# Two-layer transformer with causal attention and routed experts

A Trainium2 kernel in raw Bass, and a series of changes to it. Each change is traced through the code, then its result is given.

The kernel runs in stages (`stage_project`, `stage_attention`, `stage_output`, `stage_experts`, `stage_second`, `stage_store`); each gives the engines it uses their own programs, ordered by semaphores. `route` picks the top experts per token, gives every pick a row of a scratch tensor whose rows are grouped by expert in tiles of 128, and writes each tile's expert into `tile_e`. `stage_experts` then streams the tiles: sync loads a tile into one of `U` = 4 `xs` slots, PE transposes it and multiplies by that expert's `w1` and `w2`, ScalarE and VectorE evacuate PSUM, and sync stores the result. `rolled` runs each engine's `tick` with static ticks first, a hardware loop of four ticks per trip, and static ticks for the tail, so PE works on tiles `j`, `j - 1`, `j - 2` and `j - 3` in one tick. GpSimd finally gathers each token's rows by `slot`, and VectorE adds them, weighted, to `m.x`.

## The inputs

The reference program's inputs, by name, type and shape:

~~~text
L0_attn_hidden_states: float32 [1, 2048, 256]
L0_attn_w_qkv: float32 [768, 256]
L0_attn_w_o: float32 [256, 256]
L0_ffn_Wg: float32 [16, 256]
L0_ffn_balance_bias: float32 [16]
L0_ffn_W1: float32 [16, 256, 128]
L0_ffn_W2: float32 [16, 128, 256]
L1_attn_W: float32 [256, 768]
L1_attn_b: float32 [768]
L1_ffn_w_router: float32 [256, 16]
L1_ffn_we1: float32 [16, 256, 128]
L1_ffn_we3: float32 [16, 256, 128]
L1_ffn_we2: float32 [16, 128, 256]
L1_ffn_ws1: float32 [256, 512]
L1_ffn_ws3: float32 [256, 512]
L1_ffn_ws2: float32 [512, 256]
~~~

## The kernel

This version passes the check below. Parts that the changes do not touch are left out, as marked.

~~~python
from contextlib import ExitStack
import concourse.bass as bass
from concourse import mybir
ALU = mybir.AluOpType
ACT = mybir.ActivationFunctionType
F32 = mybir.dt.float32
BF16 = mybir.dt.bfloat16
I32 = mybir.dt.int32
U32 = mybir.dt.uint32
AX_X = mybir.AxisListType.X
P = 128
S = 2048
D = 256
T = S // P
KH = D // P
CH = 512
C = S // CH
TC = CH // P
NH = 16
HD = D // NH
HG = 4
NG = NH // HG
E = 16
HID = 128
HS = 512
TOP0, TOP1 = 2, 4
NT0 = S * TOP0 // P + E - 1
NT1 = S * TOP1 // P + E - 1
EPAD = 8
EPS = 1e-5
NEG = -1e30
PARTS = 3
Q_PART = [0, 0, 0, 1, 1, 2]
K_PART = [0, 1, 2, 0, 1, 0]
TERMS = len(Q_PART)
KROWS = TERMS * HD
MDMA = PARTS
MROWS = KROWS + PARTS
class Steps:
    def __init__(self, eng, sem):
        self.eng, self.sem, self.n = eng, sem, 0
    def __call__(self, instruction):
        instruction.then_inc(self.sem, 1)
        self.n += 1
    def sync(self):
        self.eng.wait_ge(self.sem, self.n)
    def then(self, instruction):
        self(instruction)
        self.sync()
class Memory:
    def __init__(self, nc, ctx):
        self.nc, self.ctx = nc, ctx
    def sb(self, name, shape, dt=F32):
        return self.ctx.enter_context(self.nc.sbuf_tensor(name, shape, dt))
    def ps(self, name, shape, dt=F32):
        return self.ctx.enter_context(self.nc.psum_tensor(name, shape, dt))
    def sem(self, name):
        return self.ctx.enter_context(self.nc.semaphore(name))
    def scratch(self, name, shape, dt=F32):
        return self.nc.dram_tensor(name, shape, dt, kind="Internal").ap()
def norm_chunk(dve, step, x, xn, stat, c, std_wanted, std_ready):
    mv, var, std, tmp = stat["mv"], stat["var"], stat["std"], stat["tmp"]
    tiles = range(c * TC, (c + 1) * TC)
    cs = slice(c * TC, (c + 1) * TC)
    for i in tiles:
        step(dve.bn_stats(stat["bn"][:, i, :], x[:, i, :]))
    step.sync()
    for i in tiles:
        step(dve.bn_aggr(mv[:, i, :], stat["bn"][:, i, :]))
    step.sync()
    dve.tensor_scalar(var[:, cs], mv[:, cs, 1], EPS, None, ALU.add).then_inc(std_wanted, 1)
    dve.wait_ge(std_wanted, c + 1)
    dve.wait_ge(std_ready, c + 1)
# ... lines 74 to 77 left out
    step.then(dve.tensor_tensor(std[:, cs], std[:, cs], tmp[:, cs], ALU.mult))
    for i in tiles:
        step(dve.tensor_scalar(xn[:, i, 0:D], x[:, i, :], mv[:, i, 0:1], std[:, i:i + 1],
                               ALU.subtract, ALU.mult))
def route(dve, step, r, scores, top, tiles, eps, factor, masks_ready, ranks_ready, slots_ready):
# ... lines 83 to 99 left out
    if eps:
        step.then(dve.tensor_scalar(r["sum"][:, :], r["sum"][:, :], eps, None, ALU.add))
    step.then(dve.reciprocal(r["sum"][:, :], r["sum"][:, :]))
    step(dve.scalar_tensor_tensor(r["weight"][:, :, 0:top], best[:, :, 0:top], factor,
# ... lines 104 to 107 left out
    step.then(dve.tensor_tensor_scan(before[:, :, :].rearrange("p e i -> p (e i)"),
                                     r["within"][:, :], count[:, :, :].rearrange("p e i -> p (e i)"),
                                     0.0, ALU.mult, ALU.add))
    step.then(dve.tensor_scalar(total[:, :], before[:, :, T - 1], float(P - 1), None, ALU.add))
    step.then(dve.tensor_copy(r["total_i"][:, :], total[:, :]))
    step.then(dve.tensor_scalar(r["total_i"][:, :], r["total_i"][:, :], 7, None, ALU.arith_shift_right))
    step.then(dve.tensor_copy(total[:, :], r["total_i"][:, :]))
    step.then(dve.tensor_tensor_scan(r["end"][:, :], r["ones_e"][:, :], total[:, :], 0.0, ALU.mult, ALU.add))
    step.then(dve.tensor_tensor(total[:, :], r["end"][:, :], total[:, :], ALU.subtract))
    step.then(dve.tensor_scalar(total[:, :], total[:, :], float(P), None, ALU.mult))
    step.then(dve.tensor_tensor(before[:, :, :], before[:, :, :], count[:, :, :], ALU.subtract))
    step.then(dve.tensor_tensor(before[:, :, :], before[:, :, :],
                                total[:, :].unsqueeze(2).to_broadcast([P, E, T]), ALU.add))
    step.then(dve.tensor_tensor(count[:, :, :], r["ps_rank"].rearrange("p (i e) -> p e i", e=E),
                                before[:, :, :], ALU.add))
    for k in range(top):
        step.then(dve.tensor_tensor(r["any"][:, :, :], r["hot"][:, k, :, :],
                                    count[:, :, :].rearrange("p e i -> p i e"), ALU.mult))
        step.then(dve.tensor_reduce(r["slotf"][:, k, :], r["any"][:, :, :], AX_X, ALU.add))
    dve.tensor_copy(r["slot"][:, 0:top, :], r["slotf"][:, 0:top, :]).then_inc(slots_ready, 1)
    step.then(dve.tensor_tensor(r["ended"][:, 0:tiles, :], r["end"][0:1, :].unsqueeze(1).to_broadcast([1, tiles, E]),
                                r["iota_t"][0:1, 0:tiles].unsqueeze(2).to_broadcast([1, tiles, E]), ALU.is_le))
    step.then(dve.tensor_reduce(r["tilef"][:, 0:tiles], r["ended"][:, 0:tiles, :], AX_X, ALU.add))
    step.then(dve.tensor_scalar(r["tilef"][:, 0:tiles], r["tilef"][:, 0:tiles], float(E - 1), None, ALU.min))
    dve.tensor_copy(r["tile_e"][:, EPAD:EPAD + tiles], r["tilef"][:, 0:tiles]).then_inc(slots_ready, 1)
def route_ranks(pe, r, masks_ready, ranks_ready):
    pe.wait_ge(masks_ready, 1)
    flat = r["any16"][:, :, :].rearrange("p i e -> p (i e)")
    pe.matmul(r["ps_rank"], r["before16"][:, :], flat, start=True, stop=True)
    pe.matmul(r["ps_count"], r["ones16"][:, :], flat, start=True, stop=True).then_inc(ranks_ready, 1)
def stage_project(nc, m, a):
    with ExitStack() as ctx:
        l = Memory(nc, ctx)
        wqkv = l.sb("wqkv", [P, KH, 3 * D])
        wg = l.sb("wg", [P, KH, E])
        xt = l.sb("xt", [P, KH, S])
        xn = l.sb("xn", [P, T, D])
        parts = l.sb("parts", [P, 2, PARTS, CH], BF16)
        rest = l.sb("rest", [P, 2, CH])
        bias = l.sb("bias", [P, E])
        scores = l.sb("scores", [P, T, E])
        zeros = l.sb("zeros", [P, 2048])
        ps_t = [l.ps(f"ps_t{b}", [P, KH, P]) for b in range(2)]
# ... lines 151 to 155 left out
        r["ps_rank"], r["ps_count"] = ps_r[:, 0, :], ps_r[:, 1, :]
        x_in = [l.sem(f"a_x_in{c}") for c in range(C)]
        w_in = l.sem("a_w_in")
        g_in = l.sem("a_g_in")
# ... lines 160 to 168 left out
        masks_ready, ranks_ready = l.sem("a_masks_ready"), l.sem("a_ranks_ready")
        slots_ready = l.sem("a_slots_ready")
        pool_step, consts = l.sem("a_pool"), l.sem("a_consts")
        cleared, dispatched = l.sem("a_cleared"), l.sem("a_dispatched")
# ... lines 173 to 175 left out
        def _(sp):
            for c in range(C):
                sp.dma_start(m.x[:, c * TC:(c + 1) * TC, :],
                             a["x"][0, c * CH:(c + 1) * CH, :].rearrange("(i p) d -> p i d", p=P)).then_inc(x_in[c], 16)
            sp.wait_ge(zero_ready, 1)
            for buf, tiles in ((m.xd0, NT0), (m.xd1, NT1)):
                flat = buf.rearrange("(p j) d -> p (j d)", p=P)
                for at in range(0, tiles * D, 2048):
                    w = min(2048, tiles * D - at)
                    sp.dma_start(flat[:, at:at + w], zeros[:, 0:w]).then_inc(cleared, 16)
            for n in range(4 * C):
                c, o = n // 4, n % 4
                sp.wait_ge(low_ready, n + 1)
                sp.dma_start(m.qk_parts[:, o * P:(o + 1) * P, c * CH:(c + 1) * CH].rearrange("r p t -> p r t"),
                             parts[:, n % 2, :, :]).then_inc(parts_out[n % 2], 16)
            for b in range(2):
                sp.wait_ge(parts_out[b], 16 * 2 * C)
        @block.gpsimd
        def _(pool):
            step = Steps(pool, pool_step)
            step(pool.memset(zeros[:, :], 0.0))
            pool.memset(m.ident[:, :], 0.0).then_inc(pool_step, 1)
            step.n += 1
            step.sync()
            pool.memset(m.ones_f[:, :], 1.0).then_inc(zero_ready, 1)
            step(pool.affine_select(out=m.ident[:, :], in_=m.ident[:, :], compare_op=ALU.not_equal, fill=1.0,
                                    base=0, pattern=[[-1, P]], channel_multiplier=1))
            step(pool.iota(m.iota_i[:, 0:P], [[1, P]], base=0, channel_multiplier=0))
            pool.wait_ge(zero_ready, 1)
            step(pool.affine_select(out=m.before_f[:, :], in_=m.ones_f[:, :], compare_op=ALU.is_gt, fill=0.0,
                                    base=0, pattern=[[1, P]], channel_multiplier=-1))
            step(pool.affine_select(out=m.within[:, :].rearrange("p (e i) -> p e i", i=T),
                                    in_=m.ones_f[:, 0:1].unsqueeze(2).to_broadcast([P, E, T]),
                                    compare_op=ALU.is_gt, fill=0.0, base=0, pattern=[[0, E], [1, T]],
                                    channel_multiplier=0))
            step(pool.memset(m.v_all[:, :, :, :], 0.0))
            step(pool.memset(m.r["tile_e"][:, :], 0))
            step.sync()
            step(pool.tensor_scalar(m.mask_f[:, :], m.before_f[:, :], NEG, None, ALU.mult))
            step(pool.memset(m.v_all[:, :, :, HD:HD + 1], 1.0))
            step.sync()
            pool.tensor_copy(m.iota_f[:, :], m.iota_i[:, :]).then_inc(consts, 1)
            for n in range(4 * C):
                pool.wait_ge(rest_ready, n + 1)
                pool.tensor_copy(parts[:, n % 2, 1, :], rest[:, n % 2, :]).then_inc(mid_ready, 1)
                pool.wait_ge(mid_ready, n + 1)
                pool.tensor_tensor(parts[:, n % 2, 2, :], rest[:, n % 2, :], parts[:, n % 2, 1, :],
                                   ALU.subtract).then_inc(low_ready, 1)
            pool.wait_ge(cleared, 16 * sum(-(-t * D // 2048) for t in (NT0, NT1)))
            pool.wait_ge(slots_ready, 1)
            for k in range(TOP0):
                for i in range(T):
                    pool.indirect_dma_start(out=m.xd0, out_offset=bass.IndirectOffsetOnAxis(r["slot"][:, k, i:i + 1], 0),
                                            in_=xn[:, i, :], in_offset=None).then_inc(dispatched, 16)
            pool.wait_ge(dispatched, 16 * TOP0 * T)
        @block.scalar
        def _(act):
            act.dma_start(wqkv[:, :, :], a["w_qkv_t"].rearrange("(k p) o -> p k o", p=P)).then_inc(w_in, 16)
            act.dma_start(wg[:, :, :], a["wg_t"].rearrange("(k p) e -> p k e", p=P)).then_inc(g_in, 16)
            act.dma_start(bias[:, :], a["balance_bias"].unsqueeze(0).to_broadcast([P, E])).then_inc(b_in, 16)
            for c in range(C):
                act.wait_ge(std_wanted, c + 1)
                act.activation(stat["std"][:, c * TC:(c + 1) * TC], stat["var"][:, c * TC:(c + 1) * TC],
                               ACT.Sqrt).then_inc(std_ready, 1)
            for c in range(C):
                for i in range(c * TC, (c + 1) * TC):
                    act.wait_ge(t_done, i + 1)
                    act.copy(xt[:, :, i * P:(i + 1) * P], ps_t[i % 2][:, :, :]).then_inc(xt_ready, 1)
                for n in range(4 * c, 4 * c + 4):
                    act.wait_ge(qk_done, n + 1)
                    if n >= 2:
                        act.wait_ge(parts_out[n % 2], 16 * (n // 2))
                    act.copy(parts[:, n % 2, 0, :], ps_qk[n % 2][:, :]).then_inc(high_ready, 1)
            act.wait_ge(logit_ready, 1)
            act.activation(scores[:, :, :], scores[:, :, :], ACT.Exp, scale=-1.0).then_inc(exp_ready, 1)
        @block.vector
        def _(dve):
            step = Steps(dve, step_sem)
            for c in range(C):
                dve.wait_ge(x_in[c], 16)
                norm_chunk(dve, step, m.x, xn, stat, c, std_wanted, std_ready)
                step.sync()
                dve.sem_inc(xn_ready, 1)
                if c == 0:
                    dve.wait_ge(consts, 1)
                    step(dve.tensor_copy(m.ident16[:, :], m.ident[:, :]))
                    step(dve.tensor_copy(m.ones16[:, :], m.ones_f[:, :]))
                    step(dve.tensor_copy(m.before16[:, :], m.before_f[:, :]))
                    step(dve.tensor_copy(m.mask16[:, :], m.mask_f[:, :]))
            for c in range(C):
                for n in range(4 * c, 4 * c + 4):
                    dve.wait_ge(high_ready, n + 1)
                    if n >= 2:
                        dve.wait_ge(low_ready, n - 1)
                    dve.tensor_tensor(rest[:, n % 2, :], ps_qk[n % 2][:, :], parts[:, n % 2, 0, :],
                                      ALU.subtract).then_inc(rest_ready, 1)
                for i in range(c * TC, (c + 1) * TC):
                    dve.wait_ge(v_done, i + 1)
                    dve.tensor_copy(m.v_all[:, i, :, 0:HD],
                                    ps_v[i % 2][:, :].rearrange("p (h d) -> p h d", d=HD)).then_inc(v_copied, 1)
            dve.wait_ge(b_in, 16)
            dve.wait_ge(l_done, T)
            dve.tensor_tensor(scores[:, :, :], ps_l[:, :, :], bias[:, :].unsqueeze(1).to_broadcast([P, T, E]),
                              ALU.add).then_inc(logit_ready, 1)
            dve.wait_ge(exp_ready, 1)
            step.then(dve.tensor_scalar(scores[:, :, :], scores[:, :, :], 1.0, None, ALU.add))
            step.then(dve.reciprocal(scores[:, :, :], scores[:, :, :]))
            route(dve, step, r, scores, TOP0, NT0, 1e-6, 1.0, masks_ready, ranks_ready, slots_ready)
        @block.tensor
        def _(pe):
# ... lines 286 to 317 left out
def common(nc, m):
# ... lines 319 to 321 left out
    m.ones_f = m.sb("ones_f", [P, P])
    m.ones16 = m.sb("ones16", [P, P], BF16)
    m.before_f = m.sb("before_f", [P, P])
    m.before16 = m.sb("before16", [P, P], BF16)
    m.mask_f = m.sb("mask_f", [P, P])
    m.mask16 = m.sb("mask16", [P, P], BF16)
    m.iota_i = m.sb("iota_i", [P, P], I32)
    m.iota_f = m.sb("iota_f", [P, P])
    m.within = m.sb("within", [P, E * T])
    m.stat = {"bn": m.sb("bn", [P, T, 6]), "mv": m.sb("mv", [P, T, 2]), "var": m.sb("var", [P, T]),
              "std": m.sb("std", [P, T]), "tmp": m.sb("ln_tmp", [P, T])}
    m.r = {
        "best": m.sb("best", [P, T, 8]), "arg": m.sb("arg", [P, T, 8], U32), "argf": m.sb("argf", [P, T, 8]),
        "hot": m.sb("hot", [P, TOP1, T, E]), "any": m.sb("any", [P, T, E]), "any16": m.sb("any16", [P, T, E], BF16),
        "sum": m.sb("top_sum", [P, T]), "weight": m.sb("weight", [P, T, TOP1]),
        "count": m.sb("count", [P, E, T]), "before": m.sb("before", [P, E, T]), "total": m.sb("total", [P, E]),
        "total_i": m.sb("total_i", [P, E], I32), "end": m.sb("end", [P, E]),
        "slotf": m.sb("slotf", [P, TOP1, T]), "slot": m.sb("slot", [P, TOP1, T], U32),
        "ended": m.sb("ended", [1, NT1, E]), "tilef": m.sb("tilef", [1, NT1]), "tile_e": m.sb("tile_e", [1, EPAD + NT1 + EPAD], I32),
        "iota_e": m.iota_f[:, 0:E].unsqueeze(1), "iota_t": m.iota_f, "ones_e": m.ones_f[:, 0:E],
        "within": m.within, "before16": m.before16, "ones16": m.ones16,
    }
    m.xd0 = m.scratch("xd0", [NT0 * P, D])
    m.xd1 = m.scratch("xd1", [NT1 * P, D])
    m.yd0 = m.scratch("yd0", [NT0 * P, D])
    m.yd1 = m.scratch("yd1", [NT1 * P, D])
    m.qk_parts = m.scratch("qk_parts", [PARTS, 2 * D, S], BF16)
def attention_plan():
    def exps(g, c):
        return [("exp", g, c, k, pair) for k in range(TC * (c + 1)) for pair in range(HG // 2)]
    def maxes(g, c):
        out = []
        for i in range(TC):
            for j in range(c):
                out += [("max", g, c, [(h, i, j, CH)]) for h in range(HG)]
            w = (i + 1) * P
            per = CH // w
            per = 4 if per >= 4 else 2 if per >= 2 else 1
            out += [("max", g, c, [(h, i, c, w) for h in range(h0, h0 + per)]) for h0 in range(0, HG, per)]
        return out
    def lead(chunks):
        units = []
        for n, (g, c) in enumerate(chunks):
# ... lines 365 to 367 left out
            units += mine
        return units + [("turn", *chunks[-1])]
    plan = lead([(0, 0), (0, 1)])
    for g in range(NG):
        for now, ahead in (([(g, 0), (g, 1)], [(g, 2)]), ([(g, 2)], [(g, 3)]),
                           ([(g, 3)], [(g + 1, 0), (g + 1, 1)] if g + 1 < NG else [])):
            e = [u for gc in now for u in exps(*gc)]
            s = lead(ahead) if ahead else []
            done = 0
            for n, u in enumerate(e):
                plan.append(u)
                upto = min(len(s) - 1, int((n + 1) / (0.85 * len(e)) * (len(s) - 1))) if s else 0
                if n >= 0.92 * len(e) or n == len(e) - 1:
                    upto = len(s)
                plan += s[done:upto]
                done = max(done, upto)
    return plan
def stage_attention(nc, m):
    plan = attention_plan()
# ... lines 387 to 389 left out
    with ExitStack() as ctx:
# ... lines 391 to 393 left out
        NPB = 4
# ... lines 395 to 400 left out
        NSM = 3
# ... lines 402 to 412 left out
        def last_exp(g, c):
            return max(n for n, u in enumerate(exps) if u[1:3] == (g, c)) + 1
        @block.sync
        def _(sp):
            for g in range(NG):
                if g >= 2:
                    sp.wait_ge(pv_done, last_exp(g - 2, C - 1))
                for t in range(TERMS):
                    rows_of = slice(t * HD, (t + 1) * HD)
                    src = m.qk_parts[K_PART[t], D + g * HG * HD:D + (g + 1) * HG * HD, :]
                    sp.dma_start(ks[g % 2][rows_of, :, :],
                                 src.rearrange("(h d) t -> d h t", d=HD)).then_inc(stack_in[g % 2], 16)
                    src = m.qk_parts[Q_PART[t], g * HG * HD:(g + 1) * HG * HD, :]
                    for c in range(C):
                        sp.dma_start(qs[g % 2][rows_of, c, :, :],
                                     src[:, c * CH:(c + 1) * CH].rearrange("(h d) t -> d h t", d=HD)
                                     ).then_inc(stack_in[g % 2], 16)
        @block.gpsimd
        def _(pool):
            for b in range(2):
                pool.memset(ks[b][KROWS:MROWS, :, :], 1.0).then_inc(ones_ready, 1)
            for n, (_, g, c) in enumerate(turns):
                pool.wait_ge(parts_ready, n + 1)
                for r in range(PARTS):
                    pool.dma_start(qs[g % 2][KROWS + r:KROWS + r + 1, c, :, :].rearrange("r h t -> r (h t)"),
                                   max_parts[n % 2][:, r, :]).then_inc(rows_in[n % 2], 16)
            for b in range(2):
                pool.wait_ge(rows_in[b], 16 * MDMA * len(turns) // 2)
        @block.scalar
        def _(act):
            chunks = 0
            def copy_output(n):
                g, c = exps[n][1:3]
                act.wait_ge(pv_done, n + 1)
                act.copy(m.o_t[:, g, c * CH:(c + 1) * CH], ps_o[:, :]).then_inc(o_copied, 1)
            for n, (_, g, c, k, pair) in enumerate(exps):
                off = max(0, k - TC * c) * P
                act.wait_ge(st_done, n + 1)
                if n >= NPB:
                    act.wait_ge(pv_done, n - NPB + 1)
                act.activation(probs[:, n % NPB, :, off:CH], ps_st[n % 2][:, :, off:CH], ACT.Exp,
                               scale=HD ** -0.5).then_inc(exp_done, 1)
                if n >= 1 and exps[n - 1][1:3] != (g, c):
                    copy_output(n - 1)
            copy_output(len(exps) - 1)
        @block.vector
        def _(dve):
            step = Steps(dve, step_sem)
            turned, reduced = 0, 0
            for n, u in enumerate(rows):
# ... lines 463 to 465 left out
                if u[0] == "max":
# ... lines 467 to 475 left out
                    if not after or after[0][1:3] != (g, c):
# ... lines 477 to 479 left out
                        reduced += 1
                else:
                    parts = max_parts[turned % 2]
                    turned_ps = bank[0:HG * TC, 0:P]
# ... lines 484 to 494 left out
        def _(pe):
            state = {"exp": 0, "pv": 0, "row": 0, "turn": 0, "stack": -1, "chunk": None, "out": 0}
            turn_of = {u[1:3]: n for n, u in enumerate(turns)}
            def stacks(g):
# ... lines 499 to 516 left out
            for u in plan:
                g, c = u[1:3]
                if u[0] == "exp":
# ... lines 520 to 540 left out
                    if state["exp"] - state["pv"] > 2:
                        values()
                else:
                    n = state["row"]
                    stacks(g)
# ... lines 546 to 548 left out
                    if u[0] == "max":
                        for at, (h, i, j, w) in enumerate(u[3]):
# ... lines 551 to 553 left out
                            if j == c:
                                mm = pe.matmul(cols[:, w - P:w], m.ident16[:, :], m.mask16[:, :],
                                               start=False, stop=True)
                    else:
                        pe.wait_ge(neg_ready, state["turn"] + 1)
                        state["turn"] += 1
# ... lines 560 to 564 left out
def stage_output(nc, m, a):
    with ExitStack() as ctx:
# ... lines 567 to 571 left out
        ps_o = [l.ps(f"ps_oo{b}", [P, NG, P]) for b in range(2)]
        ps_h = [l.ps(f"ps_h{b}", [P, KH, P]) for b in range(2)]
        ps_w = [l.ps(f"ps_w{b}", [P, D]) for b in range(2)]
        w_in, turned, rec_ready = l.sem("c_w_in"), l.sem("c_turned"), l.sem("c_rec_ready")
# ... lines 576 to 579 left out
        def _(sp):
            sp.dma_start(wo[:, :, :], a["w_o_t"].rearrange("(k p) o -> p k o", p=P)).then_inc(w_in, 16)
        @block.scalar
        def _(act):
            for i in range(T):
                act.wait_ge(back, i + 1)
                if i >= 2:
                    act.wait_ge(w_done, i - 1)
                act.copy(heads_t[:, i % 2, :, :], ps_h[i % 2][:, :, :]).then_inc(back_copied, 1)
        @block.vector
        def _(dve):
            def normalize(i):
                dve.wait_ge(turned, i + 1)
                if i >= 2:
                    dve.wait_ge(back, i - 1)
                    dve.wait_ge(heads_ready, i - 1)
                by_head = ps_o[i % 2][:, :, :].rearrange("p g (h w) -> p (g h) w", w=32)
                dve.reciprocal(rec[:, i % 2, :], by_head[:, :, HD]).then_inc(rec_ready, 1)
                dve.wait_ge(rec_ready, i + 1)
                dve.tensor_tensor(heads[:, i % 2, :, :], by_head[:, :, 0:HD],
                                  rec[:, i % 2, :].unsqueeze(2).to_broadcast([P, NH, HD]),
                                  ALU.mult).then_inc(heads_ready, 1)
            def add(i):
                dve.wait_ge(w_done, i + 1)
                dve.tensor_tensor(m.x[:, i, :], ps_w[i % 2][:, :], m.x[:, i, :], ALU.add).then_inc(added, 1)
            for i in range(T + 2):
                if i < T:
                    normalize(i)
                if i >= 2:
                    add(i - 2)
        @block.tensor
        def _(pe):
            pe.wait_ge(w_in, 16)
            for i in range(T + 2):
                if i < T:
                    if i >= 2:
                        pe.wait_ge(heads_ready, i - 1)
                    for g in range(NG):
                        mm = pe.transpose(ps_o[i % 2][:, g, :], m.o_t[:, g, i * P:(i + 1) * P], m.ident[:, :])
                    mm.then_inc(turned, 1)
                if 1 <= i <= T:
                    j = i - 1
                    pe.wait_ge(heads_ready, j + 1)
                    if j >= 2:
                        pe.wait_ge(back_copied, j - 1)
                    for k in range(KH):
                        mm = pe.transpose(ps_h[j % 2][:, k, :],
                                          heads[:, j % 2, k * NH // KH:(k + 1) * NH // KH, :].rearrange("p h d -> p (h d)"),
                                          m.ident[:, :])
                    mm.then_inc(back, 1)
                if i >= 2:
                    j = i - 2
                    pe.wait_ge(back_copied, j + 1)
                    if j >= 2:
                        pe.wait_ge(added, j - 1)
                    for k in range(KH):
                        mm = pe.matmul(ps_w[j % 2][:, :], heads_t[:, j % 2, k, :], wo[:, k, :],
                                       start=(k == 0), stop=(k == KH - 1))
                    mm.then_inc(w_done, 1)
def rolled(eng, lag, tiles, unroll, tick, ahead=lambda j: None):
    start = -(-(lag + 2) // unroll) * unroll
    stop = start + (tiles - start) // unroll * unroll
    for j in range(start):
        if j % unroll == 0:
            ahead(j)
        tick(j, j % unroll)
    with eng.Fori(start, stop, unroll) as j:
        ahead(j)
        for u in range(unroll):
            tick(j + u, u)
    for j in range(stop, tiles + lag):
        if j % unroll == 0:
            ahead(j)
        tick(j, j % unroll)
def stage_experts(nc, m, name, xd, yd, tiles, top, gated, w1_dram, w2_dram):
    W1 = (2 if gated else 1) * HID
    U = 4
    with ExitStack() as ctx:
        l = Memory(nc, ctx)
        w1 = l.sb(f"{name}_w1", [P, KH, E, W1])
        w2 = l.sb(f"{name}_w2", [P, E, D])
        xs = l.sb(f"{name}_xs", [P, U, D])
        xs_t = l.sb(f"{name}_xs_t", [P, 2, KH, P])
        act_out = l.sb(f"{name}_act", [P, 2, HID])
        hid = l.sb(f"{name}_hid", [P, 2, HID])
        hid_t = l.sb(f"{name}_hid_t", [P, 2, P])
        ys = l.sb(f"{name}_ys", [P, 2, D])
        yg = l.sb(f"{name}_yg", [P, 2, top, D])
        ps_x = [l.ps(f"{name}_ps_x{b}", [P, KH, P]) for b in range(2)]
        ps_h = [l.ps(f"{name}_ps_h{b}", [P, W1]) for b in range(2)]
        ps_g = [l.ps(f"{name}_ps_g{b}", [P, P]) for b in range(2)]
        ps_y = [l.ps(f"{name}_ps_y{b}", [P, D]) for b in range(2)]
        w1_in, w2_in = l.sem(f"{name}_w1_in"), l.sem(f"{name}_w2_in")
        x_in = [l.sem(f"{name}_x_in{b}") for b in range(U)]
        y_out = [l.sem(f"{name}_y_out{b}") for b in range(2)]
        gathered = [l.sem(f"{name}_gathered{b}") for b in range(2)]
        x_turned, x_copied = l.sem(f"{name}_x_turned"), l.sem(f"{name}_x_copied")
        h_done, act_done, hid_ready = l.sem(f"{name}_h_done"), l.sem(f"{name}_act_done"), l.sem(f"{name}_hid_ready")
        g_turned, g_copied = l.sem(f"{name}_g_turned"), l.sem(f"{name}_g_copied")
        y_done, y_copied = l.sem(f"{name}_y_done"), l.sem(f"{name}_y_copied")
        summed = l.sem(f"{name}_summed")
        block = ctx.enter_context(nc.Block())
        def there(j):
            return not isinstance(j, int) or 0 <= j < tiles
        def since(j, n):
            return not isinstance(j, int) or j >= n
        @block.sync
        def _(sp):
            def tick(j, u):
                if there(j):
                    if since(j, U):
                        sp.wait_ge(x_turned, j - (U - 1))
                    sp.dma_start(xs[:, u, :], xd[bass.ds(j * P, P), :]).then_inc(x_in[u], 16)
                k = j - 2 * U
                if there(k):
                    sp.wait_ge(y_copied, k + 1)
                    sp.dma_start(yd[bass.ds(k * P, P), :], ys[:, u % 2, :]).then_inc(y_out[u % 2], 16)
            rolled(sp, 2 * U, tiles, U, tick)
        @block.scalar
        def _(act):
            act.dma_start(w1[:, :, :, :], w1_dram.rearrange("(k p) (e h) -> p k e h", p=P, e=E)).then_inc(w1_in, 16)
            act.dma_start(w2[:, :, :], w2_dram.rearrange("e p d -> p e d")).then_inc(w2_in, 16)
            def tick(j, u):
                if there(j):
                    b = u % 2
                    act.wait_ge(x_turned, j + 1)
                    if since(j, 2):
                        act.wait_ge(h_done, j - 1)
                    act.copy(xs_t[:, b, :, :], ps_x[b][:, :, :]).then_inc(x_copied, 1)
                j = j - 1
                if there(j):
                    b = (u - 1) % 2
                    act.wait_ge(h_done, j + 1)
                    out = act_out if gated else hid
                    if since(j, 2):
                        act.wait_ge(hid_ready if gated else g_turned, j - 1)
                    act.activation(out[:, b, :], ps_h[b][:, 0:HID], ACT.Silu).then_inc(act_done, 1)
            rolled(act, 1, tiles, U, tick)
        @block.vector
        def _(dve):
            def tick(j, u):
                if gated and there(j - 1):
                    b = (u - 1) % 2
                    dve.wait_ge(act_done, j)
                    if since(j - 1, 2):
                        dve.wait_ge(g_turned, j - 2)
                    dve.tensor_tensor(hid[:, b, :], ps_h[b][:, HID:2 * HID], act_out[:, b, :],
                                      ALU.mult).then_inc(hid_ready, 1)
                if there(j - 2):
                    b = u % 2
                    dve.wait_ge(g_turned, j - 1)
                    if since(j - 2, 2):
                        dve.wait_ge(y_done, j - 3)
                    dve.tensor_copy(hid_t[:, b, :], ps_g[b][:, :]).then_inc(g_copied, 1)
                if there(j - 3):
                    b = (u - 3) % 2
                    dve.wait_ge(y_done, j - 2)
                    if since(j - 3, 2):
                        dve.wait_ge(y_out[b], (j - 3 - b) * 8)
                    dve.tensor_copy(ys[:, b, :], ps_y[b][:, :]).then_inc(y_copied, 1)
            rolled(dve, 3, tiles, U, tick)
            for i in range(T):
                dve.wait_ge(gathered[i % 2], 16 * top * (i // 2 + 1))
                for k in range(top):
                    dve.scalar_tensor_tensor(m.x[:, i, :], yg[:, i % 2, k, :], m.r["weight"][:, i, k:k + 1],
                                             m.x[:, i, :], ALU.mult, ALU.add).then_inc(summed, 1)
                    dve.wait_ge(summed, i * top + k + 1)
        @block.gpsimd
        def _(pool):
            for b in range(2):
                pool.wait_ge(y_out[b], 16 * ((tiles + 1 - b) // 2))
            for i in range(T):
                if i >= 2:
                    pool.wait_ge(summed, (i - 1) * top)
                for k in range(top):
                    pool.indirect_dma_start(out=yg[:, i % 2, k, :], out_offset=None, in_=yd,
                                            in_offset=bass.IndirectOffsetOnAxis(m.r["slot"][:, k, i:i + 1], 0)
                                            ).then_inc(gathered[i % 2], 16)
        @block.tensor
        def _(pe):
            pe.wait_ge(w1_in, 16)
            pe.wait_ge(w2_in, 16)
            experts = []
            def load_experts(j):
                experts[:] = nc.values_load_multi_w_load_instructions(
                    m.r["tile_e"][0:1, bass.ds(j + (EPAD - U), 2 * U)], engines=[mybir.EngineType.PE], min_val=0,
                    max_val=E - 1)[1]
            def tick(j, u):
                if there(j):
                    b = u % 2
                    pe.wait_ge(x_in[u], (j - u) * 4 + 16)
                    if since(j, 2):
                        pe.wait_ge(x_copied, j - 1)
                    for k in range(KH):
                        mm = pe.transpose(ps_x[b][:, k, :], xs[:, u, k * P:(k + 1) * P], m.ident[:, :])
                    mm.then_inc(x_turned, 1)
                if there(j - 1):
                    b = (u - 1) % 2
                    e = experts[U + u - 1]
                    pe.wait_ge(x_copied, j)
                    if since(j - 1, 2):
                        pe.wait_ge(hid_ready if gated else act_done, j - 2)
                    for k in range(KH):
                        mm = pe.matmul(ps_h[b][:, :], xs_t[:, b, k, :], w1[:, k, bass.ds(e, 1), :],
                                       start=(k == 0), stop=(k == KH - 1))
                    mm.then_inc(h_done, 1)
                if there(j - 2):
                    b = u % 2
                    pe.wait_ge(hid_ready if gated else act_done, j - 1)
                    if since(j - 2, 2):
                        pe.wait_ge(g_copied, j - 3)
                    pe.transpose(ps_g[b][:, :], hid[:, b, :], m.ident[:, :]).then_inc(g_turned, 1)
                if there(j - 3):
                    b = (u - 3) % 2
                    e = experts[U + u - 3]
                    pe.wait_ge(g_copied, j - 2)
                    if since(j - 3, 2):
                        pe.wait_ge(y_copied, j - 4)
                    pe.matmul(ps_y[b][:, :], hid_t[:, b, :], w2[:, bass.ds(e, 1), :],
                              start=True, stop=True).then_inc(y_done, 1)
            rolled(pe, 3, tiles, U, tick, load_experts)
def stage_second(nc, m, a):
    with ExitStack() as ctx:
        l = Memory(nc, ctx)
        DP = D + 1
        xn = l.sb("xn2", [P, T, DP])
        xt = l.sb("xt2", [P, KH, S])
        w = l.sb("w_attn", [P, KH, 3 * D])
        wr = l.sb("w_router", [P, KH, E])
        ws1 = l.sb("ws1", [P, KH, HS])
        ws3 = l.sb("ws3", [P, KH, HS])
        ws2 = l.sb("ws2", [P, HS // P, D])
        bias = l.sb("bias_qkv", [P, 3 * D])
        scores = l.sb("scores2", [P, T, E])
        peak = l.sb("peak", [P, T])
        gram = l.sb("gram", [P, KH, DP])
        sums = l.sb("sums", [P, KH, P])
        prod = l.sb("prod", [P, KH, 3 * D])
        square = l.sb("square", [P, 2 * D])
# ... lines 819 to 835 left out
        logit_ready, exp_ready = l.sem("e_logit_ready"), l.sem("e_exp_ready")
        masks_ready, ranks_ready, slots_ready = l.sem("e_masks_ready"), l.sem("e_ranks_ready"), l.sem("e_slots_ready")
        dispatched = l.sem("e_dispatched")
        gram_done, gram_copied = l.sem("e_gram_done"), l.sem("e_gram_copied")
# ... lines 840 to 847 left out
        def _(sp):
            sp.dma_start(w[:, :, :], a["w_attn"].rearrange("(k p) o -> p k o", p=P)).then_inc(w_in, 16)
            sp.dma_start(wr[:, :, :], a["w_router"].rearrange("(k p) e -> p k e", p=P)).then_inc(w_in, 16)
            sp.dma_start(bias[:, :], a["b_attn"].unsqueeze(0).to_broadcast([P, 3 * D])).then_inc(b_in, 16)
            sp.dma_start(ws1[:, :, :], a["ws1"].rearrange("(k p) o -> p k o", p=P)).then_inc(s_in, 16)
            sp.dma_start(ws3[:, :, :], a["ws3"].rearrange("(k p) o -> p k o", p=P)).then_inc(s_in, 16)
            sp.dma_start(ws2[:, :, :], a["ws2"].rearrange("(k p) o -> p k o", p=P)).then_inc(s_in, 16)
        @block.gpsimd
        def _(pool):
            pool.memset(xn[:, :, D:DP], 1.0).then_inc(ones_ready, 1)
            pool.wait_ge(slots_ready, 1)
            for k in range(TOP1):
                for i in range(T):
                    pool.indirect_dma_start(out=m.xd1, out_offset=bass.IndirectOffsetOnAxis(r["slot"][:, k, i:i + 1], 0),
                                            in_=xn[:, i, 0:D], in_offset=None).then_inc(dispatched, 16)
            pool.wait_ge(dispatched, 16 * TOP1 * T)
        @block.scalar
        def _(act):
            for c in range(C):
                act.wait_ge(std_wanted, c + 1)
                act.activation(stat["std"][:, c * TC:(c + 1) * TC], stat["var"][:, c * TC:(c + 1) * TC],
                               ACT.Sqrt).then_inc(std_ready, 1)
            for i in range(T):
                act.wait_ge(t_done, i + 1)
                act.copy(xt[:, :, i * P:(i + 1) * P],
                         ps_t[i % 2][:, 0:D].rearrange("p (k t) -> p k t", k=KH)).then_inc(xt_ready, 1)
            act.wait_ge(logit_ready, 1)
            act.activation(scores[:, :, :], scores[:, :, :], ACT.Exp).then_inc(exp_ready, 1)
            act.wait_ge(gram_done, 1)
            for k in range(KH):
                act.copy(gram[:, k, :], ps_g[k][:, :]).then_inc(gram_copied, 1)
            act.wait_ge(square_ready, 1)
            act.activation(root[:, :], square[:, :], ACT.Sqrt).then_inc(root_ready, 1)
            for n in range(len(units)):
                act.wait_ge(a_done, n + 1)
                if n >= 1:
                    act.wait_ge(hid_ready, n)
                act.activation(gate[:, :], ps_ab[0][:, :], ACT.Silu).then_inc(gate_ready, 1)
        @block.vector
        def _(dve):
# ... lines 888 to 899 left out
            step.then(dve.tensor_tensor(scores[:, :, :], scores[:, :, :],
                                        peak[:, :].unsqueeze(2).to_broadcast([P, T, E]), ALU.mult))
            route(dve, step, r, scores, TOP1, NT1, 0.0, TOP1 / (TOP1 + 1), masks_ready, ranks_ready, slots_ready)
            dve.wait_ge(gram_copied, KH)
            for k in range(KH):
# ... lines 905 to 913 left out
            dve.wait_ge(norms_done, 1)
            step.then(dve.tensor_scalar(t1[:, :], bqk, float(S), None, ALU.mult))
            step.then(dve.scalar_tensor_tensor(t1[:, :], ps_ab[1][:, :], 2.0, t1[:, :], ALU.mult, ALU.add))
            step.then(dve.tensor_tensor(t1[:, :], t1[:, :], bqk, ALU.mult))
# ... lines 918 to 952 left out
        def _(pe):
# ... lines 954 to 981 left out
            for k in range(KH):
                pe.matmul(ps_ab[1][:, :], sums[:, k, :], w[:, k, 0:2 * D], start=(k == 0), stop=(k == KH - 1))
            pe.wait_ge(slots_ready, 1)
            for k in range(KH):
                pe.matmul(ps_o[:, 1, :], sums[:, k, :], w[:, k, 2 * D:3 * D], start=(k == 0), stop=(k == KH - 1))
# ... lines 987 to 1027 left out
        def _(sp):
            for c in range(C):
                sp.dma_start(out[0, c * CH:(c + 1) * CH, :].rearrange("(i p) d -> p i d", p=P),
                             m.x[:, c * TC:(c + 1) * TC, :]).then_inc(stored, 16)
            sp.wait_ge(stored, 16 * C)
# ... lines 1033 to 1047 left out
def kernel(L0_attn_hidden_states, L0_attn_w_qkv, L0_attn_w_o, L0_ffn_Wg, L0_ffn_balance_bias, L0_ffn_W1, L0_ffn_W2,
# ... lines 1049 to 1053 left out
    def experts_last(w):
        return w.transpose(1, 0, 2).reshape(w.shape[1], -1)
# ... lines 1056 to 1064 left out
    a = {name: nc.dram_tensor(f"in_{name}", v.shape, mybir.dt.from_np(v.dtype), kind="ExternalInput").ap()
         for name, v in arrays.items()}
    out = nc.dram_tensor("out", (1, S, D), F32, kind="ExternalOutput").ap()
# ... lines 1068 to 1071 left out
~~~

## The check

Each version is built for the chip and then run in the instruction-level simulator with its race detector on. The run must end, and the outputs must be finite and agree with the reference within bounds. A version can fail by a data race (a PSUM bank conflict among them), a semaphore race, a deadlock, NaN or inf, wrong values, a read of memory that it has not written, or a refusal by the build. The simulator fills memory that was never written with NaN and refuses most reads of bytes that still belong to an earlier tile.

## Change 1, to the kernel above

~~~diff
--- before.py
+++ after.py
@@ -26,7 +26,6 @@
 TOP0, TOP1 = 2, 4
 NT0 = S * TOP0 // P + E - 1
 NT1 = S * TOP1 // P + E - 1
-EPAD = 8
 EPS = 1e-5
 NEG = -1e30
 PARTS = 3
@@ -129,7 +128,7 @@
                                 r["iota_t"][0:1, 0:tiles].unsqueeze(2).to_broadcast([1, tiles, E]), ALU.is_le))
     step.then(dve.tensor_reduce(r["tilef"][:, 0:tiles], r["ended"][:, 0:tiles, :], AX_X, ALU.add))
     step.then(dve.tensor_scalar(r["tilef"][:, 0:tiles], r["tilef"][:, 0:tiles], float(E - 1), None, ALU.min))
-    dve.tensor_copy(r["tile_e"][:, EPAD:EPAD + tiles], r["tilef"][:, 0:tiles]).then_inc(slots_ready, 1)
+    dve.tensor_copy(r["tile_e"][:, 0:tiles], r["tilef"][:, 0:tiles]).then_inc(slots_ready, 1)
 def route_ranks(pe, r, masks_ready, ranks_ready):
     pe.wait_ge(masks_ready, 1)
     flat = r["any16"][:, :, :].rearrange("p i e -> p (i e)")
@@ -337,7 +336,7 @@
         "count": m.sb("count", [P, E, T]), "before": m.sb("before", [P, E, T]), "total": m.sb("total", [P, E]),
         "total_i": m.sb("total_i", [P, E], I32), "end": m.sb("end", [P, E]),
         "slotf": m.sb("slotf", [P, TOP1, T]), "slot": m.sb("slot", [P, TOP1, T], U32),
-        "ended": m.sb("ended", [1, NT1, E]), "tilef": m.sb("tilef", [1, NT1]), "tile_e": m.sb("tile_e", [1, EPAD + NT1 + EPAD], I32),
+        "ended": m.sb("ended", [1, NT1, E]), "tilef": m.sb("tilef", [1, NT1]), "tile_e": m.sb("tile_e", [1, NT1], I32),
         "iota_e": m.iota_f[:, 0:E].unsqueeze(1), "iota_t": m.iota_f, "ones_e": m.ones_f[:, 0:E],
         "within": m.within, "before16": m.before16, "ones16": m.ones16,
     }
@@ -636,20 +635,15 @@
                         mm = pe.matmul(ps_w[j % 2][:, :], heads_t[:, j % 2, k, :], wo[:, k, :],
                                        start=(k == 0), stop=(k == KH - 1))
                     mm.then_inc(w_done, 1)
-def rolled(eng, lag, tiles, unroll, tick, ahead=lambda j: None):
+def rolled(eng, lag, tiles, unroll, tick):
     start = -(-(lag + 2) // unroll) * unroll
     stop = start + (tiles - start) // unroll * unroll
     for j in range(start):
-        if j % unroll == 0:
-            ahead(j)
         tick(j, j % unroll)
     with eng.Fori(start, stop, unroll) as j:
-        ahead(j)
         for u in range(unroll):
             tick(j + u, u)
     for j in range(stop, tiles + lag):
-        if j % unroll == 0:
-            ahead(j)
         tick(j, j % unroll)
 def stage_experts(nc, m, name, xd, yd, tiles, top, gated, w1_dram, w2_dram):
     W1 = (2 if gated else 1) * HID
@@ -759,11 +753,8 @@
         def _(pe):
             pe.wait_ge(w1_in, 16)
             pe.wait_ge(w2_in, 16)
-            experts = []
-            def load_experts(j):
-                experts[:] = nc.values_load_multi_w_load_instructions(
-                    m.r["tile_e"][0:1, bass.ds(j + (EPAD - U), 2 * U)], engines=[mybir.EngineType.PE], min_val=0,
-                    max_val=E - 1)[1]
+            def expert(j):
+                return pe.value_load(m.r["tile_e"][0:1, bass.ds(j, 1)], min_val=0, max_val=E - 1)
             def tick(j, u):
                 if there(j):
                     b = u % 2
@@ -775,7 +766,7 @@
                     mm.then_inc(x_turned, 1)
                 if there(j - 1):
                     b = (u - 1) % 2
-                    e = experts[U + u - 1]
+                    e = expert(j - 1)
                     pe.wait_ge(x_copied, j)
                     if since(j - 1, 2):
                         pe.wait_ge(hid_ready if gated else act_done, j - 2)
@@ -791,13 +782,13 @@
                     pe.transpose(ps_g[b][:, :], hid[:, b, :], m.ident[:, :]).then_inc(g_turned, 1)
                 if there(j - 3):
                     b = (u - 3) % 2
-                    e = experts[U + u - 3]
+                    e = expert(j - 3)
                     pe.wait_ge(g_copied, j - 2)
                     if since(j - 3, 2):
                         pe.wait_ge(y_copied, j - 4)
                     pe.matmul(ps_y[b][:, :], hid_t[:, b, :], w2[:, bass.ds(e, 1), :],
                               start=True, stop=True).then_inc(y_done, 1)
-            rolled(pe, 3, tiles, U, tick, load_experts)
+            rolled(pe, 3, tiles, U, tick)
 def stage_second(nc, m, a):
     with ExitStack() as ctx:
         l = Memory(nc, ctx)
~~~

The change removes the padding of `tile_e` and replaces the windowed `load_experts` by one `value_load` per tile before each expert matmul. Two things are to be checked: whether `expert(j - 1)` and `expert(j - 3)` read only entries of `tile_e` that `route` wrote for those tiles, and whether each loaded value stays in its register until its matmul has used it.

`expert(j - 1)` stands under `if there(j - 1)` and `expert(j - 3)` under `if there(j - 3)`, and for an integer `there` demands 0 to `tiles - 1`. With 47 tiles, `rolled` starts its loop at 8 and stops at 44, so in the loop the indices run from 5 to 42. The tail ticks 44 to 49 add at most index 46. `route` writes `tile_e[:, 0:tiles]`, elements 0 to 46; with 79 tiles the reads end at 78 and so does the write. Element `t` holds tile `t`'s expert, and both reader and writer now use offset 0, so the index matches the tile that the `w1` or `w2` matmul processes.

The first load is followed by the two `w1` matmuls that use it, and only after them does PE's program reach the load for `w2`, which its single matmul uses. The Trainium skill (TensorE: Matmul & The Clock Gate) has a matmul's operand addresses extracted at decode and dispatch, so a later load on PE's in-order program cannot redirect one already dispatched. Each matmul therefore sees its own tile's expert.

Verdict: it passes the check.

Result: the version passed the check.

## Change 2, to the kernel above

~~~diff
--- before.py
+++ after.py
@@ -129,7 +129,7 @@
                                 r["iota_t"][0:1, 0:tiles].unsqueeze(2).to_broadcast([1, tiles, E]), ALU.is_le))
     step.then(dve.tensor_reduce(r["tilef"][:, 0:tiles], r["ended"][:, 0:tiles, :], AX_X, ALU.add))
     step.then(dve.tensor_scalar(r["tilef"][:, 0:tiles], r["tilef"][:, 0:tiles], float(E - 1), None, ALU.min))
-    dve.tensor_copy(r["tile_e"][:, EPAD:EPAD + tiles], r["tilef"][:, 0:tiles]).then_inc(slots_ready, 1)
+    dve.tensor_copy(r["tile_e"][:, 0:tiles], r["tilef"][:, 0:tiles]).then_inc(slots_ready, 1)
 def route_ranks(pe, r, masks_ready, ranks_ready):
     pe.wait_ge(masks_ready, 1)
     flat = r["any16"][:, :, :].rearrange("p i e -> p (i e)")
~~~

The change makes `route` write the tile experts at the start of `tile_e` instead of at offset `EPAD`, with the reader left as it was. Two things are to be checked: whether every element in the window that `load_experts` reads has been written, and whether `experts[U + u - 1]` and `experts[U + u - 3]` hold the entries of the tiles being multiplied.

`load_experts(j)` reads eight elements from `j + (EPAD - U)`, that is `j + 4` to `j + 11`. The GpSimd memset still writes all 8 + 79 + 8 = 95 elements of `tile_e`. In the first layer the windows go from 4..11 up to 52..59, in the second up to 84..91, so every element read has been written.

Window position `U + u - 1` at base `j` is element `j + u + 7`, which is 8 above tile `j + u - 1`; position `U + u - 3` is likewise 8 above its tile. `route` now puts tile `t`'s expert at element `t`, so tile `t` is multiplied with the expert of tile `t + 8`, and tiles 39 to 46 of the first layer get the memset's 0.

The counts of ended experts never fall from tile to tile. A slot is computed per token and expert, so the first expert that has rows fills at most 2,048 / 128 = 16 tiles, while 4,096 rows need at least 32. The last tile of that expert holds real rows, and the tile eight further on belongs to a later expert, so those rows meet the wrong `w1` and `w2`.

Verdict: it gives wrong values.

Result: the version gave wrong values.

~~~text
output 0 (1, 2048, 256): relative error 2.997e-01 (under 2e-2 is asked for); farthest at (0, 927, 24): 2.1563944816589355 for -1.6904219388961792
~~~

## Change 3, to the kernel above

~~~diff
--- before.py
+++ after.py
@@ -209,7 +209,6 @@
                                     compare_op=ALU.is_gt, fill=0.0, base=0, pattern=[[0, E], [1, T]],
                                     channel_multiplier=0))
             step(pool.memset(m.v_all[:, :, :, :], 0.0))
-            step(pool.memset(m.r["tile_e"][:, :], 0))
             step.sync()
             step(pool.tensor_scalar(m.mask_f[:, :], m.before_f[:, :], NEG, None, ALU.mult))
             step(pool.memset(m.v_all[:, :, :, HD:HD + 1], 1.0))
~~~

The change removes the GpSimd memset that zeroes all of `tile_e`, padding included, and leaves the windowed `load_experts` as it was. Two things are to be checked: whether `step.sync()` in the `pool` function still waits for the count its remaining instructions reach, and whether every element of `tile_e` in the `2 * U` window of `load_experts` is written before it is read.

`Steps` adds one to `n` for each increment it attaches. Before the second `step.sync()` GpSimd now issues seven counted instructions, `zeros`, `ident`, the `ident` select, `iota`, `before_f`, `within` and `v_all`, and the wait is for 7. The two instructions after it bring the count to 9, and the third `step.sync()` waits for 9, so the waits still match.

The memset was the only printed writer of the padding. `route` writes `tile_e[:, EPAD:EPAD + tiles]`, which in the first layer is elements 8 to 54. Before PE's first static tick `rolled` calls `ahead(0)`, and `load_experts(0)` reads eight elements from `0 + (8 - 4)`, that is 4 to 11. Elements 4 to 7 were never written, so the very first window on `tile_e` is partly uninitialized. The window at `j` = 48, elements 52 to 59, would also cover 55 to 59, but PE meets the window at 0 first.

Ticks 0 to 3 index only positions 4 to 6 of that window in their matmuls, so no weight address on a chip depends on the four stray values. The check still refuses the read itself.

Verdict: it reads memory that it has not written, or goes out of bounds.

Result: the version read memory that it had not written, or went out of bounds.

~~~text
RuntimeError: Attempt to read data for sbuf tensor tile_e (id: 40) accessed memory that's partially uninitialized
~~~
